# A change to a kernel

A Trainium2 kernel in raw Bass. Each change is traced through the code before it is run; then its result is given, and at the end why.

## The inputs

From the reference program:

~~~python
kernel_name = 'mk_xattn_ffn_d2_seqx_r8_1c0767'
~~~

The reference program's inputs, by name, type and shape:

~~~text
x: float32 [4, 256, 256]
ctx_512: float32 [4, 256, 64]
mask_SxS2_bk1: bool [256, 256]
mask_BxS2_bf0: bool [4, 256]
L0_xattn_W_k: float32 [64, 64]
L0_xattn_b_k: float32 [64]
L0_xattn_ln_gamma: float32 [256]
L0_xattn_ln_beta: float32 [256]
L0_ffn_gate_w: float32 [256, 8]
L0_ffn_w1: float32 [8, 256, 1024]
L0_ffn_b1: float32 [8, 1024]
L0_ffn_w2: float32 [8, 1024, 256]
L0_ffn_b2: float32 [8, 256]
L0_ffn_wd: float32 [8, 256, 32]
L0_ffn_wu: float32 [8, 32, 256]
L0_ffn_sw1: float32 [256, 1024]
L0_ffn_sb1: float32 [1024]
L0_ffn_sw2: float32 [1024, 256]
L0_ffn_sb2: float32 [256]
L0_ffn_swd: float32 [256, 32]
L0_ffn_swu: float32 [32, 256]
L1_xattn_Wq: float32 [64, 64]
L1_xattn_bq: float32 [64]
L1_xattn_Wk: float32 [64, 64]
L1_xattn_bk: float32 [64]
L1_ffn_lut: float32 [16]
L1_ffn_gate_idx: int32 [688, 256]
L1_ffn_up_idx: int32 [688, 256]
L1_ffn_down_idx: int32 [256, 688]
~~~

## The kernel

This version passes the check below. Parts that the changes do not touch are left out, as marked.

~~~python
from contextlib import ExitStack
import concourse.bass as bass
from concourse import mybir
F32 = mybir.dt.float32
F32R = mybir.dt.float32r
BF16 = mybir.dt.bfloat16
I32 = mybir.dt.int32
U32 = mybir.dt.uint32
U8 = mybir.dt.uint8
ALU = mybir.AluOpType
ACT = mybir.ActivationFunctionType
AX = mybir.AxisListType
P = 128
B, S, D = 4, 256, 256
NTOK = B * S
T = NTOK // P
HT = T // 2
DK = D // P
H = 64
E, TOPK, RANK = 8, 2, 32
# ... lines 21 to 23 left out
NF = HID // P
STEPS = NF + 1
UNITS = E + 2
UTOK = NTOK // 2
# ... lines 28 to 40 left out
CONSTS = 8 + E
TOKEN = D + TOPK
ROW = TOKEN + 1
def program(nc, t):
    xbuf = t["xbuf"]
    ctx = ExitStack()
    with ctx:
        def sb(name, shape, dt=F32):
            return ctx.enter_context(nc.sbuf_tensor(name, shape, dt))
        def sem(name):
            return ctx.enter_context(nc.semaphore(name))
        ident = sb("ident", [P, P])
        before = sb("before", [P, P], BF16)
# ... lines 54 to 62 left out
        gate_w = sb("gate_w", [P, DK, E])
        gate_parts = sb("gate_parts", [P, DK, P], F32R)
        small = sb("small", [H, NTOK])
        logitsT = small[0:2 * E, :]
        low32 = small[:, 0:UTOK]
# ... lines 68 to 74 left out
        pad_u8 = sb("pad_u8", [P, B, S], U8)
        mask_add = sb("mask_add", [P, T, S], BF16)
        xT_hi = sb("xT_hi", [P, 2, DK, UTOK], F32R)
        xT_lo = sb("xT_lo", [P, 2, DK, UTOK], F32R)
# ... lines 79 to 81 left out
        raw1 = sb("raw1", [P, STEPS, D])
        w_hi = sb("w_hi", [P, STEPS, D], F32R)
        w_lo = sb("w_lo", [P, STEPS, D], F32R)
        raw2 = sb("raw2", [P, 2, STEPS, D])
# ... lines 86 to 88 left out
        lowrank = sb("lowrank", [P, UTOK], F32R)
        low_third = sb("low_third", [P, 2, SLOTS - 2 * P])
        w_up = sb("w_up", [P, D], F32R)
# ... lines 92 to 110 left out
        ctx_sum = sb("ctx_sum", [H, B])
# ... lines 112 to 136 left out
        yb = [ctx.enter_context(nc.psum_tensor(f"yb{i}", [P, 512], F32)) for i in range(2)]
        tb = [ctx.enter_context(nc.psum_tensor(f"tb{i}", [P, 512], F32)) for i in range(2)]
        rb = ctx.enter_context(nc.psum_tensor("rb", [P, 512], F32))
        down_banks = (rb, yb[0])
        lt_banks = (rb, tb[0])
        ct_banks = (rb, tb[1])
        sc_banks = (yb[0], yb[1], tb[0], tb[0])
# ... lines 144 to 146 left out
        x_in = [sem(f"x_in{b}") for b in range(B)]
        ctx_in = sem("ctx_in")
        ln_in = sem("ln_in")
        gate_in = sem("gate_in")
# ... lines 151 to 154 left out
        raw2_in = [[sem(f"raw2_in{p}_{q}") for q in range(3)] for p in range(2)]
# ... lines 156 to 161 left out
        x_back = [sem(f"x_back{b}") for b in range(B)]
# ... lines 163 to 165 left out
        consts_ok = sem("consts_ok")
# ... lines 167 to 177 left out
        kv_sb = sem("kv_sb")
# ... lines 179 to 186 left out
        exp_ok = sem("exp_ok")
        xn_ok = sem("xn_ok")
        qk_mm = sem("qk_mm")
        qk_sb = sem("qk_sb")
        sc_mm = sem("sc_mm")
        sc_sb = sem("sc_sb")
        gate_ok = sem("gate_ok")
# ... lines 194 to 210 left out
        w_lo_ok = sem("w_lo_ok")
# ... lines 212 to 217 left out
        up_hi_ok = sem("up_hi_ok")
# ... lines 219 to 225 left out
        sm_in = sem("sm_in")
# ... lines 227 to 238 left out
        def blocks_of(shared):
            return UTOK // P if shared else SLOTS // P
        def hidden(s, shared, turn):
            if shared:
                at = turn * NF * SLOTS + s % RING * UTOK
                return h32[:, at:at + UTOK]
# ... lines 245 to 250 left out
        def u_is(u, n):
            return isinstance(u, int) and u == n
# ... lines 253 to 258 left out
        def columns_of(shared):
            return UTOK if shared else SLOTS
        @block.sync
        def _(sp):
            for b in range(B):
# ... lines 264 to 270 left out
            sp.dma_start(gate_w[:, :, :], t["gate_w"].rearrange("(k p) e -> p k e", p=P)).then_inc(gate_in, 16)
# ... lines 272 to 277 left out
            for q in range(3):
                sp.dma_start(raw2[:, 0, 3 * q:3 * q + 3, :], third(t["w2pack"], 0, q)).then_inc(raw2_in[0][q], 16)
# ... lines 280 to 286 left out
            def refill(u, src, turn):
                for q in range(3):
                    sp.wait_ge(w_lo_ok, (u - 1) * STEPS + 3 * q + 3)
                    sp.dma_start(raw1[:, 3 * q:3 * q + 3, :], third(t["w1pack"], src, q)).then_inc(raw1_in[q], 16)
                if u_is(u, 2):
                    sp.wait_ge(mm2, STEPS)
                elif not u_is(u, 1):
                    sp.wait_ge(third_mm, u - 2)
                for q in range(3):
                    sp.dma_start(raw2[:, turn, 3 * q:3 * q + 3, :], third(t["w2pack"], src, q))\
                        .then_inc(raw2_in[turn][q], 16)
            def load_rows(u, turn, reused=True):
                rows = t["xbuf"][u - 1, :, :]
                sp.wait_ge(scattered, 16 * T * TOPK)
                if u_is(u, 1):
                    sp.wait_ge(sc_mm, B)
# ... lines 303 to 308 left out
            def keep_x(half):
                ts = slice(HT * half, HT * half + HT)
                rows = t["xacc"][UTOK * half:UTOK * half + UTOK, :]
                sp.dma_start(rows.rearrange("(i p) d -> p i d", p=P), x[:, ts, :]).then_inc(x_kept, 16)
            refill(1, 1, 1)
            sp.wait_ge(xn_ok, T)
# ... lines 315 to 335 left out
            for b in range(B):
                sp.dma_start(x[:, 2 * b:2 * b + 2, :],
                             t["xacc"][S * b:S * b + S, :].rearrange("(i p) d -> p i d", p=P)).then_inc(x_back[b], 16)
            for b in range(B):
# ... lines 340 to 342 left out
            sp.wait_ge(out_done, 16 * B)
        @block.gpsimd
        def _(gp):
            gp.memset(minus_half[:, :], -0.5).then_inc(consts_ok, 1)
# ... lines 347 to 359 left out
            def inv_std(stage, b, eps):
                ts = slice(2 * b, 2 * b + 2)
                gp.wait_ge(mv_ok[stage], 2 * b + 2)
                gp.tensor_scalar(vare[:, stage, ts], mv[:, stage, ts, 1], eps, None, ALU.add).then_inc(vare_ok, 1)
                powers(stage, b)
            def inv_sim(b):
                ts = slice(2 * b, 2 * b + 2)
                gp.wait_ge(ssq_ok, 2 * b + 2)
                gp.tensor_scalar(vare[:, 1, ts], ssq[:, ts], 1.0 / S, S * 1e-6 * S * S, ALU.mult, ALU.add)\
                    .then_inc(vare_ok, 1)
                powers(1, b)
            gp.memset(ones[:, :], 1.0).then_inc(consts_ok, 1)
            gp.memset(xg[:, :, 2, :], 0.0).then_inc(consts_ok, 1)
            gp.wait_ge(consts_ok, 1)
            inv_std(0, 0, 1e-5)
            gp.iota(xn[:, :, TOKEN], pattern=[[P, T]], base=1, channel_multiplier=1,
                    allow_small_or_imprecise_dtypes=True).then_inc(consts_ok, 1)
# ... lines 377 to 380 left out
            inv_std(0, 1, 1e-5)
            for e in range(E):
                gp.memset(expert_no[:, e:e + 1], float(e)).then_inc(consts_ok, 1)
            gp.memset(up_sign[:, :], -1.0).then_inc(raw_consts, 1)
            gp.wait_ge(raw_consts, 7)
            gp.memset(round_of[0:CAP - P, 1, 0:1], 1.0).then_inc(consts_ok, 1)
            gp.memset(round_of[0:CAP - P, 1, 1:2], 0.0).then_inc(consts_ok, 1)
            gp.memset(gate_parts[:, :, :].bitcast(F32), 0.0).then_inc(consts_ok, 1)
            gp.affine_select(out=before[:, :], in_=before[:, :], compare_op=ALU.is_gt, fill=0.0,
                             base=0, pattern=[[1, P]], channel_multiplier=-1).then_inc(consts_ok, 1)
            gp.wait_ge(consts_ok, CONSTS)
# ... lines 392 to 396 left out
            gp.memset(third_at[H:P, :], -1.0).then_inc(ones_row, 1)
            gp.wait_ge(ones_row, 2)
            gp.memset(low_third[:, :, :], 0.0).then_inc(ones_row, 1)
            gp.wait_ge(ones_row, 3)
            gp.memset(lowrank[H + RANK:P, :].bitcast(F32), 1.0).then_inc(ones_row, 1)
            gp.wait_ge(ones_row, 4)
            gp.memset(up_sign[H + RANK:H + RANK + 1, :], 0.0).then_inc(ones_row, 1)
            gp.wait_ge(ones_row, 5)
            gp.memset(low_third[H + RANK:H + RANK + 1, :, :], 1.0).then_inc(ones_row, 1)
            gp.wait_ge(ones_row, 6)
            def split_lo(j, slot):
                gp.wait_ge(w_hi_ok, j + 1)
                gp.tensor_tensor(w_lo[:, slot, :], raw1[:, slot, :], w_hi[:, slot, :].bitcast(F32), ALU.subtract)\
# ... lines 410 to 430 stand in the diff
            def scatter(tile):
                for k in range(TOPK):
                    gp.indirect_dma_start(rows, bass.IndirectOffsetOnAxis(ap=put_i[:, tile, k:k + 1], axis=0),
                                          xn[:, tile, :], None, bounds_check=E * SLOTS - 1, oob_is_err=False)\
                        .then_inc(scattered, 16)
            for half in range(2):
                gp.wait_ge(put_ok, half + 1)
                gp.wait_ge(wtok_ok, half + 1)
                for tile in range(HT * half, HT * half + HT):
                    scatter(tile)
            acc_third = t["xacc"].rearrange("r (h d) -> (r h) d", d=P)
            def scatter_y(u, turn):
                gp.wait_ge(slot_ok, u)
                if not u_is(u, 1):
# ... lines 445 to 457 left out
            inv_std(3, 0, 1e-5)
            inv_std(3, 1, 1e-5)
            inv_std(4, 0, 1e-5)
            for n in range(B * NG):
# ... lines 462 to 465 left out
                if n == 0:
                    inv_std(4, 1, 1e-5)
                elif n == 3:
                    inv_std(3, 2, 1e-5)
                elif n == 4:
                    inv_std(3, 3, 1e-5)
                elif n == 8:
                    inv_std(4, 2, 1e-5)
                elif n == 13:
                    inv_std(4, 3, 1e-5)
        @block.tensor
        def _(pe):
            def keep_busy(n, bank):
                for _ in range(n):
                    pe.matmul(bank[:, S:2 * S], idle_rows[:, 0:P], idle_rows[:, :], start=True, stop=True)
            pe.wait_ge(idle_ok, 1)
            keep_busy(20, yb[1])
            pe.wait_ge(ctx_in, 32)
            def values(half):
                for j in range(HT * half, HT * half + HT):
                    mm = pe.matmul((hb[2], rb)[half][:, j * H:(j + 1) * H],
                                   ctxT[:, j * P:(j + 1) * P], projw[:, 0, :], start=True, stop=True)
                mm.then_inc(kv_mm, 1)
            def project(n):
                pe.wait_ge(ctxc_ok, 2 * n + 2)
                pe.matmul(hb[n][0:H, :], projw[0:H, 0, :], ctxc[:, n * 512:(n + 1) * 512], start=True, stop=True)\
                    .then_inc(kvT_mm, 1)
# ... lines 493 to 503 left out
            def mix(b):
                pe.wait_ge(pT_sb, b + 1)
                pe.wait_ge(kv_sb, b // 2 + 1)
                if b >= 2:
                    pe.wait_ge(outT_sb, b - 1)
                for k in range(2):
                    mm = pe.matmul(yb[b % 2][0:H, 0:S], kv[:, 2 * b + k, :], pT[:, b % 2, k, :],
                                   start=(k == 0), stop=(k == 1))
                mm.then_inc(outT_mm, 1)
            def similar(b):
                pe.wait_ge(outT_sb, b + 1)
                pe.wait_ge(kvT_sb, 1 if b == 0 else 2)
                if b == RING:
                    pe.wait_ge(sm_in, 2)
                for i in range(2):
                    mm = pe.matmul(hb[b % RING][:, i * S:(i + 1) * S], outT[:, b % 2, i * P:(i + 1) * P],
# ... lines 520 to 538 stand in the diff
            mix(2)
            transpose_p(3)
            keep_busy(3, yb[1])
            similar(2)
            mix(3)
            keep_busy(3, yb[0])
            similar(3)
            pe.wait_ge(pT_sb, B)
            pe.wait_ge(outT_sb, B)
            for w, bank in ((1, tb), (2, yb)):
                for n in range(2):
                    pe.matmul(bank[n][0:H, :], projw[:, w, :], ctxT[:, n * 512:(n + 1) * 512],
                              start=True, stop=True).then_inc(qk_mm, 1)
            def score(b):
                pe.wait_ge(qk_sb, 4)
                if b == 3:
                    pe.wait_ge(sc_sb, 3)
                for i in range(2):
# ... lines 557 to 564 stand in the diff
                        n = min(P, width - c * P)
                        mm = pe.transpose(tb[k][:, c * P:c * P + n], rows(c)[0:n, k * P:(k + 1) * P],
                                          ident[0:n, 0:n])
                mm.then_inc(xT_mm, 1)
            def token_rows(half):
                pe.wait_ge(xn_ok, HT * half + HT)
                if half:
                    pe.wait_ge(xT_lo_ok, 1)
                transpose_rows(lambda c: xn[:, HT * half + c, :], HT, UTOK)
            def logits_of(half):
                pe.wait_ge(xT_lo_ok, half + 1)
                for n in range(2 * DK):
                    k, a = n % DK, (xT_hi, xT_lo)[n // DK]
                    mm = pe.matmul(lt_banks[half][:, :], gate_parts[:, k, :], a[:, half, k, :],
# ... lines 579 to 583 left out
                    at = (HT * half + j) * P
                    mm = pe.transpose(ct_banks[half][:, j * 2 * E:(j + 1) * 2 * E], logitsT[:, at:at + P],
                                      ident[0:2 * E, 0:2 * E])
                mm.then_inc(logits_mm, 1)
            def count(half):
                pe.wait_ge(onehot_ok, half + 1)
                w = TOPK * E
                t0 = HT * half
                pe.matmul(counts[half], before[:, :], onehot[:, t0:t0 + HT, :, :].rearrange("p t k e -> p (t k e)"),
                          start=True, stop=False, skip_group_check=True)
                last = t0 + HT - 2
                for j in range(last + 1):
                    to = max(j + 1 - t0, 0)
                    src = onehot[:, j, :, :].rearrange("p k e -> p (k e)").unsqueeze(1)
# ... lines 598 to 611 stand in the diff
                if s > RING:
                    pe.wait_ge(h32_ok, u * NF + s - RING)
                elif s == RING:
                    if shared:
                        pe.wait_ge(low32_ok, u + 1)
                    else:
                        pe.wait_ge(low_third_ok, u)
                elif not u_is(u, 0):
                    pe.wait_ge(h32_ok, u * NF + s - RING + 1)
                n = columns_of(shared)
                terms = [(w, a, k) for k in range(DK) for w, a in ((w_hi, xT_hi), (w_lo, xT_hi), (w_hi, xT_lo))]
                for i, (w, a, k) in enumerate(terms):
                    mm = pe.matmul(hb[s % RING][:, 0:n], w[:, s, k * P:(k + 1) * P], a[:, turn, k, 0:n],
                                   start=(i == 0), stop=(i == len(terms) - 1))
                mm.then_inc(mm1, 1)
            def second(u, s, shared, turn, loads=None):
                if loads is not None and s % 3 == 0:
                    pe.wait_ge(raw2_in[turn][s // 3], loads)
# ... lines 630 to 634 left out
                for c in range(blocks_of(shared)):
                    rows = slice(c * P, (c + 1) * P)
                    if s > 0:
                        h, w = hidden(s - 1, shared, turn)[:, rows], raw2[:, turn, s, :]
                    else:
                        h, w = lowrank[:, rows], w_up[:, :]
                    mm = pe.matmul(yb[c // 2][:, (c % 2) * D:(c % 2 + 1) * D], h, w,
                                   start=(s == 0 and c % 2 == 0), stop=(s == STEPS - 1), skip_group_check=True)
                mm.then_inc(mm2, 1)
            def third_block(u, turn):
                if u_is(u, 1):
                    pe.wait_ge(shared_read, 2)
                else:
                    pe.wait_ge(y_read, u * 3 - 3)
                pe.wait_ge(low_third_ok, u)
                rows = slice(2 * P, SLOTS)
                for s in range(STEPS):
                    for half in range(2):
                        mm = pe.matmul(yb[1][half * H:(half + 1) * H, 0:P],
                                       hidden(s - 1, False, turn)[:, rows] if s > 0 else low_third[:, turn, :],
                                       raw2[:, turn, s, half * P:(half + 1) * P],
                                       start=(s == 0), stop=(s == STEPS - 1), skip_group_check=True)
                mm.then_inc(third_mm, 1)
            def unit(u, turn, shared=False, after_shared=False, rows=None):
                pe.wait_ge(xT_lo_ok, u + 2 if not shared or u else 1)
                loads = (u - turn) * 8 + 16
                for s in range(STEPS):
# ... lines 662 to 673 stand in the diff
                        elif u_is(u, 0):
                            pe.wait_ge(sc_sb, 2)
                        elif shared:
                            pe.wait_ge(y_read, u * 3 - 3)
                        else:
# ... lines 679 to 685 stand in the diff
                        second(u - 1, STEPS + s - LAG, after_shared, 1 - turn)
                        if s == LAG - 1 and not after_shared:
                            third_block(u - 1, 1 - turn)
                    if rows is not None and s == 5:
                        rows(u + 1, 1 - turn)
                    if u_is(u, 0):
                        if s == 0:
# ... lines 693 to 698 stand in the diff
                            score(3)
            def expert_rows(u, turn):
                pe.wait_ge(xT_lo_ok, u + 1)
                if u_is(u, 1):
                    pe.wait_ge(sc_sb, B)
                if isinstance(u, int):
                    pe.wait_ge(xg_in[turn], 48 * ((u + 1) // 2))
                else:
                    pe.wait_ge(xg_in[turn], (u + turn) * 24)
                transpose_rows(lambda c: xg[:, turn, c, :], 3, SLOTS)
            def shared_rows(u, turn):
                pe.wait_ge(xT_lo_ok, u + 1)
                transpose_rows(lambda c: xn[:, 4 + c, :], 4, UTOK)
            pe.wait_ge(ones_row, 6)
# ... lines 713 to 720 left out
            for s in range(STEPS - LAG, STEPS):
# ... lines 722 to 767 left out
            for n in range(B * NG + LAG):
                if n < B * NG:
# ... lines 770 to 772 left out
                if n % NG == 4 and n // NG + 1 < B:
                    transpose_x3(n // NG + 1)
        @block.scalar
        def _(act):
            def copy(dst, src, scale=1.0):
                return act.activation(dst, src, ACT.Copy, scale=scale)
            def pT_copy(b):
# ... lines 780 to 782 left out
                copy(pT[:, b % 2, :, :], tb[b % 2][:, :].rearrange("p (k s) -> p k s", k=2)).then_inc(pT_sb, 1)
            def outT_copy(b):
                act.wait_ge(outT_mm, b + 1)
                if b >= 2:
                    act.wait_ge(sim_mm, b - 1)
                copy(outT[:, b % 2, :], yb[b % 2][0:H, 0:S]).then_inc(outT_sb, 1)
            def exps(which, b):
                for i in range(2):
                    tile = 2 * b + i
                    act.wait_ge(nmx_ok, 2 * (which * B + b) + i + 1)
                    row = exp_rows(which, b)[:, i, :]
                    act.activation(row, row, ACT.Exp, bias=nmx[:, which, tile:tile + 1],
                                   scale=rstd[:, 3, tile:tile + 1] if which else 1.0, accum_out=esum[:, which, tile:tile + 1]).then_inc(exp_ok, 1)
            def split_hi(j, slot, u):
                act.wait_ge(raw1_in[slot // 3], u * 16 + 16)
                if not isinstance(j, int) or j >= STEPS:
                    act.wait_ge(mm1, j - STEPS + 1)
                copy(w_hi[:, slot, :], raw1[:, slot, :]).then_inc(w_hi_ok, 1)
            def squares(b):
                act.wait_ge(sim_mm, b + 1)
                for i in range(2):
                    tile = 2 * b + i
                    act.activation(exp_rows(0, b)[:, i, :], hb[b % RING][:, i * S:(i + 1) * S], ACT.Square,
                                   accum_out=ssq[:, tile:tile + 1]).then_inc(ssq_ok, 1)
            def values_copy(half):
                act.wait_ge(kv_mm, half + 1)
                tiles = slice(HT * half, HT * half + HT)
                copy(kv[:, tiles, :], (hb[2], rb)[half][:, :].rearrange("p (t h) -> p t h", h=H)[:, tiles, :])\
                    .then_inc(kv_sb, 1)
            def kvT_copy(n):
# ... lines 813 to 851 stand in the diff
                     scale=float(H) ** -0.5).then_inc(sc_sb, 1)
            def rows_hi(count, turn, width):
                act.wait_ge(xT_mm, count)
                for k in range(DK):
                    copy(xT_hi[:, turn, k, 0:width], tb[k][:, 0:width]).then_inc(xT_hi_ok, 1)
            def logits_copy(half):
                act.wait_ge(logitsT_mm, half + 1)
                copy(logitsT[:, half * UTOK:(half + 1) * UTOK], lt_banks[half][0:2 * E, :]).then_inc(logitsT_sb, 1)
            def logits_exp(half):
# ... lines 861 to 873 stand in the diff
                act.wait_ge(mm1, g + 1)
                if shared:
                    if g >= RING:
                        act.wait_ge(mm2, g - RING + 1)
                elif s == 0 and not u_is(u, 1):
                    if u_is(u, 2):
                        act.wait_ge(mm2, STEPS)
                    else:
                        act.wait_ge(third_mm, u - 2)
                if s == 0 and not u_is(u, 0):
                    act.wait_ge(mm2, u * STEPS - STEPS + 1)
                    act.wait_ge(low_ok, u)
                bank = hb[s % RING]
# ... lines 887 to 896 left out
            def up_hi(u, turn):
                act.wait_ge(raw2_in[turn][0], (u - turn) * 8 + 16)
                if not u_is(u, 0):
                    act.wait_ge(mm2, u * STEPS - STEPS + 1)
                copy(w_up[:, :], raw2[:, turn, 0, :]).then_inc(up_hi_ok, 1)
            def read_y(u, g, turn):
                act.wait_ge(mm2, g)
                if not isinstance(u, int) or u > 1:
                    act.wait_ge(y_out[0], u * 32 - 32)
                act.wait_ge(wsel_ok, u)
                for c in range(2):
                    copy(ysb[:, c, :], yb[0][:, c * D:(c + 1) * D], scale=wsel[:, turn, c:c + 1]).then_inc(y_read, 1)
                act.wait_ge(third_mm, u)
                if not isinstance(u, int) or u > 1:
                    act.wait_ge(y_out[1], u * 16 - 16)
                copy(ysb[:, 2, 0:P], yb[1][:, 0:P], scale=wsel[:, turn, 2:3]).then_inc(y_read, 1)
            def unit(u, turn, shared=False, after_shared=False, width=0):
                for s in range(STEPS):
                    g = u * STEPS + s
                    gelu(u, g, s, shared, turn)
# ... lines 917 to 932 stand in the diff
                    if s == 7 and not u_is(u, E + 1):
                        up_hi(u + 1, 1 - turn)
# ... lines 935 to 941 stand in the diff
            with act.Fori(2, E - 1, 2) as u:
                unit(u, 0, width=SLOTS)
                unit(u + 1, 1, width=SLOTS)
            unit(E, 0, width=UTOK)
            unit(E + 1, 1, shared=True)
            def x3T_copy(b):
                act.wait_ge(x3T_mm, b + 1)
                if b >= 2:
                    act.wait_ge(gu_mm, (b - 1) * NG)
                copy(xT_hi[:, b % 2, :, 0:S], tb[b % 2][:, :].rearrange("p (k s) -> p k s", k=DK)).then_inc(x3T_hi, 1)
            x3T_copy(0)
            for n in range(B * NG):
                b, f = n // NG, n % NG
                if n == 9:
                    exps(1, 2)
                    exps(1, 3)
                act.wait_ge(gu_mm, n + 1)
                act.activation(gate_of(n % RING), hb[n % RING][:, 0:S], ACT.Silu).then_inc(silu_ok, 1)
                if f == 4 and b + 1 < B:
                    x3T_copy(b + 1)
        @block.vector
        def _(dve):
# ... lines 964 to 1047 left out
                        .then_inc(lk, 1)
            def first_stats(b):
                dve.wait_ge(x_in[b], 16)
                for tile in (2 * b, 2 * b + 1):
                    stats(0, tile, x[:, tile, :])
            def first_norm(b):
                dve.wait_ge(rstd_ok[0], b + 1)
                for tile in (2 * b, 2 * b + 1):
                    normalise(0, tile, xn[:, tile, 0:D], x[:, tile, :], p_ok)
            def centre(b):
                cols = slice(b * S, (b + 1) * S)
                if b == 0:
                    dve.wait_ge(ctx_in, 32)
                own(dve.tensor_reduce(ctx_sum[:, b:b + 1], ctxT[0:H, cols], AX.X, ALU.add))
# ... lines 1062 to 1073 stand in the diff
            first_norm(2)
            first_norm(3)
            dve.wait_ge(ln_in, 32)
            def sim_rows(b):
                dve.wait_ge(rstd_ok[1], b + 1)
                for i in range(2):
                    tile = 2 * b + i
                    dve.scalar_tensor_tensor(out=exp_rows(0, b)[:, i, :], in0=hb[b % RING][:, i * S:(i + 1) * S],
                                             scalar=rstd[:, 1, tile:tile + 1], in1=gamma[:, :],
                                             op0=ALU.mult, op1=ALU.mult).then_inc(sm_in, 1)
                for i in range(2):
                    col = slice(2 * b + i, 2 * b + i + 1)
                    row = exp_rows(0, b)[:, i, :]
                    dve.wait_ge(sm_in, 2 * b + i + 1)
                    own(dve.tensor_tensor_reduce(row, row, beta[:, :], 1.0, LOWEST, ALU.add, ALU.max, mx[:, 0, col]))
                    dve.tensor_scalar(nmx[:, 0, col], mx[:, 0, col], -1.0, 0.0, ALU.mult, ALU.add).then_inc(nmx_ok, 1)
            def add_probs(which, b, stage, rows=(0, 1)):
                ts = slice(2 * b, 2 * b + 2)
                dve.wait_ge(exp_ok, 2 * (which * B + b) + 2)
# ... lines 1093 to 1099 left out
                    stats(stage, tile, x[:, tile, :])
            def norm_x(stage, b, done):
                dve.wait_ge(rstd_ok[stage], b + 1)
                for tile in (2 * b, 2 * b + 1):
                    normalise(stage, tile, xn[:, tile, 0:D], x[:, tile, :], done)
            def rows_lo(count, turn, width):
                for k in range(DK):
                    dve.wait_ge(xT_hi_ok, (count - 1) * DK + k + 1)
                    ins = dve.tensor_tensor(xT_lo[:, turn, k, 0:width], tb[k][:, 0:width],
                                            xT_hi[:, turn, k, 0:width].bitcast(F32), ALU.subtract)
                ins.then_inc(xT_lo_ok, 1)
            dve.wait_ge(lut_in, 16)
            own(dve.tensor_tensor(lut_x[:, :], lut_i[:, 0:LUTN:2], lut_i[:, 1:LUTN:2], ALU.bitwise_xor))
# ... lines 1113 to 1127 stand in the diff
                n_rt["n"] += 1
            def rt_wait():
                dve.wait_ge(rt, n_rt["n"])
            def choose(half):
                ts = slice(HT * half, HT * half + HT)
                dve.wait_ge(logits_mm, half + 1)
                dve.wait_ge(consts_ok, CONSTS)
                rts(dve.tensor_copy(logits[:, ts, :], parts[half][:, :, 0, :]))
                rt_wait()
                rts(dve.tensor_tensor(logits[:, ts, :], logits[:, ts, :], parts[half][:, :, 1, :], ALU.add))
                rt_wait()
                for tile in range(HT * half, HT * half + HT):
                    rts(dve.max(top8[:, tile, :], logits[:, tile, :]))
                rt_wait()
                for tile in range(HT * half, HT * half + HT):
                    rts(dve.max_index(topi[:, tile, :], top8[:, tile, :], logits[:, tile, :]))
                rts(dve.tensor_tensor(ldiff[:, ts, 0:E], logits[:, ts, :], top8[:, ts, 0:1].broadcast_to([P, HT, E]),
                                      ALU.subtract))
                dve.tensor_tensor(ldiff[:, ts, E:E + TOPK], top8[:, ts, 0:TOPK],
                                  top8[:, ts, 0:1].broadcast_to([P, HT, TOPK]), ALU.subtract).then_inc(ldiff_ok, 1)
                rt_wait()
                rts(dve.tensor_copy(topf[:, ts, :], topi[:, ts, 0:TOPK]))
                rt_wait()
                shape = [P, HT, TOPK, E]
                dve.tensor_tensor(onehot[:, ts, :, :], topf[:, ts, :].unsqueeze(3).broadcast_to(shape),
                                  expert_no[:, :].unsqueeze(1).unsqueeze(1).broadcast_to(shape), ALU.is_equal)\
                    .then_inc(onehot_ok, 1)
                for k in range(TOPK):
                    rts(dve.tensor_scalar(base[:, ts, k:k + 1], topf[:, ts, k:k + 1], float(SLOTS), float(k * CAP),
                                          ALU.mult, ALU.add))
            def route(half):
                ts = slice(HT * half, HT * half + HT)
                dve.wait_ge(lexp_ok, half + 1)
                rts(dve.tensor_reduce(lrs[:, ts], lexp[:, ts, 0:E], AX.X, ALU.add))
                dve.wait_ge(counts_mm, half + 1)
                dve.wait_ge(onehot_ok, half + 1)
                rts(dve.tensor_tensor(poh[:, ts, :, :], onehot[:, ts, :, :],
                                      counts[half].rearrange("p (t k e) -> p t k e", t=HT, k=TOPK), ALU.mult))
                rt_wait()
                rts(dve.reciprocal(lrs[:, ts], lrs[:, ts]))
                rts(dve.tensor_reduce(pos[:, ts, :], poh[:, ts, :, :], AX.X, ALU.add))
                rt_wait()
                dve.tensor_tensor(xn[:, ts, D:TOKEN], lexp[:, ts, E:E + TOPK],
                                  lrs[:, ts].unsqueeze(2).broadcast_to([P, HT, TOPK]), ALU.mult).then_inc(wtok_ok, 1)
                rts(dve.tensor_scalar(over[:, ts, :], pos[:, ts, :], float(CAP), BIG, ALU.is_ge, ALU.mult))
                rts(dve.tensor_tensor(put_f[:, ts, :], pos[:, ts, :], base[:, ts, :], ALU.add))
                rt_wait()
                rts(dve.tensor_tensor(put_f[:, ts, :], put_f[:, ts, :], over[:, ts, :], ALU.add))
                rt_wait()
                dve.tensor_copy(put_i[:, ts, :], put_f[:, ts, :]).then_inc(put_ok, 1)
# ... lines 1178 to 1187 left out
            def up_rows(u, turn):
                if u_is(u, 0):
                    dve.wait_ge(ones_row, 6)
                dve.wait_ge(up_hi_ok, u + 1)
                dve.scalar_tensor_tensor(out=w_up[H:P, :], in0=w_up[H:P, :].bitcast(F32), scalar=up_sign[H:P, 0:1],
                                         in1=raw2[H:P, turn, 0, :], op0=ALU.mult, op1=ALU.add).then_inc(up_ok, 1)
# ... lines 1194 to 1207 left out
            def unit(u, turn, shared=False, after_shared=False, width=0, extra=None):
                for s in range(STEPS):
                    if s == 1 and u:
                        low_rows(u, UTOK if shared else SLOTS)
                    if s in (5, 6) and u_is(u, E + 1):
# ... lines 1213 to 1216 left out
                    if s == 6 and width:
                        rows_lo(u + 3, 1 - turn, width)
                        if width == SLOTS:
                            weights_of(u + 1, 1 - turn)
                    if (s + AHEAD >= STEPS) if u == 0 else (u <= E or s + AHEAD < STEPS):
# ... lines 1222 to 1226 left out
            def add_shared(half):
                dve.wait_ge(mm2, STEPS if half == 0 else UNITS * STEPS)
                for i in range(2):
                    ts = slice(4 * half + 2 * i, 4 * half + 2 * i + 2)
                    dve.scalar_tensor_tensor(out=x[:, ts, :], in0=yb[i][:, :].rearrange("p (c d) -> p c d", c=2),
# ... lines 1232 to 1252 left out
            def weights_lo(u, s):
                j, slot = u * STEPS + s + AHEAD, (s + AHEAD) % STEPS
                dve.wait_ge(w_hi_ok, j + 1)
                if j == STEPS:
                    dve.wait_ge(w_lo_ok, STEPS)
                dve.tensor_tensor(w_lo[:, slot, :], raw1[:, slot, :], w_hi[:, slot, :].bitcast(F32), ALU.subtract)\
                    .then_inc(w_lo_ok, 1)
            def low_rows(u, n):
                dve.wait_ge(low_hi_ok, u + 1)
                dve.wait_ge(low32_ok, u + 1)
                dve.tensor_tensor(lowrank[RANK:H, 0:n], low32[RANK:H, 0:n], lowrank[RANK:H, 0:n].bitcast(F32),
                                  ALU.subtract).then_inc(low_ok, 1)
            def unit0_extra(s):
                if s == 3:
                    choose(1)
                elif s == 4:
                    route(1)
            def codes_of(job):
                def extra(s):
                    lookup(job, 2 * s)
                    lookup(job, 2 * s + 1)
                return extra
            def tail(s):
                if s < B:
                    build_mask(s)
                if s == B:
                    dead_rows()
# ... lines 1280 to 1293 stand in the diff
            unit(1, 1, after_shared=True, width=SLOTS, extra=codes_of(0))
            for u in range(2, E):
                unit(u, u % 2, width=SLOTS, extra=codes_of(u - 1))
            unit(E, 0, width=UTOK, extra=codes_of(E - 1))
            dve.wait_ge(shared_read, 2)
            unit(E + 1, 1, shared=True, extra=tail)
            norm_x(4, 0, x3n_ok)
            add_probs(1, 1, 4, (0,))
            def x3T_split(b):
                dve.wait_ge(x3T_hi, b + 1)
                dve.tensor_tensor(xT_lo[:, b % 2, :, 0:S], tb[b % 2][:, :].rearrange("p (k s) -> p k s", k=DK),
                                  xT_hi[:, b % 2, :, 0:S].bitcast(F32), ALU.subtract).then_inc(x3T_lo, 1)
            def finish(b):
# ... lines 1307 to 1311 left out
            for n in range(B * NG):
# ... lines 1313 to 1321 left out
                elif n == 2:
                    for later in range(2, B):
# ... lines 1324 to 1345 left out
                if f == 4 and b + 1 < B:
# ... lines 1347 to 1349 left out
            finish(B - 1)
def kernel(**inputs):
# ... lines 1352 to 1358 left out
    def stream(w1, w2, wd, wu, b2):
# ... lines 1360 to 1363 left out
        return (np.concatenate([low, first], axis=1).reshape(P, STEPS * D),
                np.concatenate([up, second], axis=1).reshape(P, STEPS * D))
    ffn = {n: arr("L0_ffn_" + n) for n in
           ("w1", "b1", "w2", "b2", "wd", "wu", "sw1", "sb1", "sw2", "sb2", "swd", "swu", "gate_w")}
# ... lines 1368 to 1380 left out
    arrays = {
        "x": arr("x"), "ctxT": ctxT, "projw": projw,
        "gamma": lanes(arr("L0_xattn_ln_gamma")), "beta": lanes(arr("L0_xattn_ln_beta")),
        "gate_w": ffn["gate_w"], "b1": b1, "w1pack": w1pack, "w2pack": w2pack,
# ... lines 1385 to 1393 left out
    tensors["out"] = nc.dram_tensor("out_dram", (B, S, D), F32, kind="ExternalOutput").ap()
    program(nc, tensors)
    return run_bass_kernel_spmd(nc, [arrays], core_ids=[0]).results[0]["out_dram"]
~~~

## The check

Each version is built for the chip and then run in the instruction-level simulator with its race detector on. The run must end, and the outputs must be finite and agree with the reference within bounds. A version can fail by a data race, a semaphore race, a deadlock, NaN or inf, wrong values, a read of memory that it has not written, or a refusal by the build. The simulator fills memory that was never written with NaN and refuses most reads of bytes that still belong to an earlier tile.

## Change 1, to the kernel above

~~~diff
--- before.py
+++ after.py
@@ -410,21 +410,17 @@
                     .then_inc(w_lo_ok, 1)
             inv_std(0, 2, 1e-5)
             inv_std(0, 3, 1e-5)
-            inv_sim(0)
+            for b in range(3):
+                inv_sim(b)
+            inv_std(2, 0, 1e-5)
             split_lo(0, 0)
-            inv_sim(1)
-            split_lo(1, 1)
-            inv_sim(2)
-            split_lo(2, 2)
-            inv_std(2, 0, 1e-5)
             inv_sim(3)
-            split_lo(3, 3)
             inv_std(2, 1, 1e-5)
-            split_lo(4, 4)
-            split_lo(5, 5)
+            for j in range(1, 5):
+                split_lo(j, j)
             inv_std(2, 2, 1e-5)
             inv_std(2, 3, 1e-5)
-            for j in range(6, STEPS):
+            for j in range(5, STEPS):
                 split_lo(j, j)
             gp.wait_ge(xbuf_zero, 16 * E + 16)
             rows = t["xbuf"].rearrange("e s d -> (e s) d")
@@ -520,19 +516,17 @@
                                    kvT[:, b * S:(b + 1) * S], start=True, stop=True)
                 mm.then_inc(sim_mm, 1)
             values(0)
-            keep_busy(7, yb[1])
+            values(1)
             project(0)
+            project(1)
             keep_busy(2, yb[1])
             transpose_p(0)
-            values(1)
-            keep_busy(3, yb[1])
+            keep_busy(4, yb[1])
             mix(0)
             transpose_p(1)
-            keep_busy(2, yb[1])
+            keep_busy(3, yb[1])
             similar(0)
-            keep_busy(2, yb[1])
             mix(1)
-            project(1)
             transpose_p(2)
             keep_busy(3, yb[0])
             similar(1)
@@ -557,8 +551,6 @@
                     mm = pe.matmul(sc_banks[b][:, i * S:(i + 1) * S], qT[:, b // 2, b % 2, i * P:(i + 1) * P],
                                    kT[:, b * S:(b + 1) * S], start=True, stop=True)
                 mm.then_inc(sc_mm, 1)
-            score(0)
-            score(1)
             def transpose_rows(rows, blocks, width):
                 for k in range(DK):
                     for c in range(blocks):
@@ -598,14 +590,13 @@
                     mm = pe.matmul(counts[half][:, to * w:], ones[:, :], src.broadcast_to([P, HT - to, w]),
                                    start=False, stop=(j == last), skip_group_check=True)
                 mm.then_inc(counts_mm, 1)
+            pe.wait_ge(qk_sb, 2)
+            pe.wait_ge(kv_sb, 2)
+            pe.wait_ge(consts_ok, CONSTS)
+            token_rows(0)
+            score(0)
+            score(1)
             pe.wait_ge(gate_ok, 2)
-            pe.wait_ge(consts_ok, CONSTS)
-            pe.wait_ge(kv_sb, 2)
-            pe.wait_ge(exp_ok, 4)
-            keep_busy(8, rb)
-            pe.wait_ge(xn_ok, 2)
-            keep_busy(4, rb)
-            token_rows(0)
             logits_of(0)
             def first(g, u, s, shared, turn):
                 pe.wait_ge(w_lo_ok, g + 1)
@@ -662,12 +653,10 @@
                     g = u * STEPS + s
                     first(g, u, s, shared, turn)
                     if u_is(u, 0):
-                        if s == 3:
-                            token_rows(1)
+                        if s == 1:
+                            count(0)
                         elif s == 4:
                             logits_rows(1)
-                        elif s == 5:
-                            count(1)
                     if s == LAG + 1:
                         if after_shared:
                             pe.wait_ge(shared_read, 2)
@@ -679,7 +668,7 @@
                             pe.wait_ge(y_read, u * 3 - 4)
                         second(u, 0, shared, turn, loads)
                         if u_is(u, 0):
-                            count(0)
+                            token_rows(1)
                     if s > LAG:
                         second(u, s - LAG, shared, turn, loads)
                     elif s < LAG and (not isinstance(u, int) or u > 0):
@@ -693,6 +682,8 @@
                             logits_rows(0)
                         elif s == 3:
                             logits_of(1)
+                        elif s == 4:
+                            count(1)
                         elif s == 6:
                             score(2)
                         elif s == 7:
@@ -813,39 +804,37 @@
                 act.wait_ge(kvT_mm, n + 1)
                 copy(kvT[:, n * 512:(n + 1) * 512], hb[n][0:H, :]).then_inc(kvT_sb, 1)
             values_copy(0)
+            values_copy(1)
             kvT_copy(0)
+            kvT_copy(1)
             pT_copy(0)
-            values_copy(1)
             outT_copy(0)
             pT_copy(1)
             squares(0)
             outT_copy(1)
-            kvT_copy(1)
             pT_copy(2)
             squares(1)
             outT_copy(2)
             pT_copy(3)
             exps(0, 0)
+            outT_copy(3)
             squares(2)
-            outT_copy(3)
+            exps(0, 1)
             split_hi(0, 0, 0)
             squares(3)
-            exps(0, 1)
-            split_hi(1, 1, 0)
-            act.wait_ge(gate_in, 16)
-            act.wait_ge(consts_ok, CONSTS)
-            copy(gate_parts[:, :, 0:E], gate_w[:, :, :]).then_inc(gate_ok, 1)
             for n in range(4):
                 act.wait_ge(qk_mm, n + 1)
                 if n < 2:
                     copy(qT[:, n, :, :], tb[n][0:H, :].rearrange("p (k s) -> p k s", k=2)).then_inc(qk_sb, 1)
                 else:
                     copy(kT[:, (n - 2) * 512:(n - 1) * 512], yb[n - 2][0:H, :]).then_inc(qk_sb, 1)
+            act.wait_ge(gate_in, 16)
+            act.wait_ge(consts_ok, CONSTS)
+            copy(gate_parts[:, :, 0:E], gate_w[:, :, :]).then_inc(gate_ok, 1)
+            split_hi(1, 1, 0)
             split_hi(2, 2, 0)
-            split_hi(3, 3, 0)
-            exps(0, 2)
-            for j in range(4, STEPS - 3):
-                split_hi(j, j, 0)
+            act.wait_ge(raw2_in[0][0], 16)
+            copy(w_up[:, :], raw2[:, 0, 0, :]).then_inc(up_hi_ok, 1)
             def score_copy(b):
                 act.wait_ge(sc_mm, b + 1)
                 copy(scores[:, 2 * b:2 * b + 2, :], sc_banks[b][:, :].rearrange("p (i s) -> p i s", i=2),
@@ -861,13 +850,16 @@
                 ts = slice(HT * half, HT * half + HT)
                 act.wait_ge(ldiff_ok, half + 1)
                 act.activation(lexp[:, ts, :], ldiff[:, ts, :], ACT.Exp).then_inc(lexp_ok, 1)
+            rows_hi(1, 0, UTOK)
             score_copy(0)
+            exps(0, 2)
             score_copy(1)
-            rows_hi(1, 0, UTOK)
+            logits_copy(0)
+            for j in range(3, 5):
+                split_hi(j, j, 0)
+            logits_exp(0)
             exps(0, 3)
-            logits_copy(0)
-            for j in range(6, STEPS):
-                split_hi(j, j, 0)
+            split_hi(5, 5, 0)
             act.wait_ge(bias_in, 16)
             def gelu(u, g, s, shared, turn):
                 n = columns_of(shared)
@@ -917,16 +909,15 @@
                     if u_is(u, 0):
                         if s == 3:
                             rows_hi(2, 1, UTOK)
-                            logits_exp(0)
                             logits_copy(1)
-                        elif s == 5:
+                        elif s == 4:
                             logits_exp(1)
                         elif s in (7, 8):
                             score_copy(s - 5)
                     if s == 1 and not after_shared and (not isinstance(u, int) or u > 0):
                         read_y(u - 1, u * STEPS, 1 - turn)
                     next_unit = s + AHEAD >= STEPS
-                    if not u_is(u, 0 if not next_unit else E + 1):
+                    if not next_unit or not u_is(u, E + 1):
                         split_hi(g + AHEAD, (s + AHEAD) % STEPS, u + (s + AHEAD) // STEPS)
                     if s == 6 and width:
                         rows_hi(u + 3, 1 - turn, width)
@@ -935,7 +926,6 @@
                     if u_is(u, E + 1) and s == 6:
                         exps(1, 0)
                         exps(1, 1)
-            up_hi(0, 0)
             unit(0, 0, shared=True)
             rows_hi(3, 1, SLOTS)
             unit(1, 1, after_shared=True, width=SLOTS)
@@ -1062,12 +1052,10 @@
                 dve.tensor_scalar(ctxc[:, cols], ctxT[0:H, cols], float(S), ctx_sum[:, b:b + 1], ALU.mult, ALU.subtract)\
                     .then_inc(ctxc_ok, 1)
             first_stats(0)
-            centre(0)
-            centre(1)
+            for b in range(B):
+                centre(b)
             first_norm(0)
             first_stats(1)
-            centre(2)
-            centre(3)
             first_norm(1)
             first_stats(2)
             first_stats(3)
@@ -1113,15 +1101,15 @@
             sim_rows(0)
             sim_rows(1)
             add_probs(0, 0, 2)
-            sim_rows(2)
             add_probs(0, 1, 2)
             norm_x(2, 0, xn_ok)
             norm_x(2, 1, xn_ok)
             dve.wait_ge(gate_ok, 1)
             dve.tensor_tensor(gate_parts[:, :, E:2 * E], gate_w[:, :, :], gate_parts[:, :, 0:E].bitcast(F32),
                               ALU.subtract).then_inc(gate_ok, 1)
+            sim_rows(2)
+            rows_lo(1, 0, UTOK)
             sim_rows(3)
-            rows_lo(1, 0, UTOK)
             n_rt = {"n": 0}
             def rts(ins):
                 ins.then_inc(rt, 1)
@@ -1280,14 +1268,14 @@
                 if s == 7:
                     add_probs(1, 0, 4)
             add_probs(0, 2, 2)
+            choose(0)
             up_rows(0, 0)
-            low_rows(0, UTOK)
+            route(0)
             add_probs(0, 3, 2)
             norm_x(2, 2, xn_ok)
             norm_x(2, 3, xn_ok)
-            choose(0)
+            low_rows(0, UTOK)
             rows_lo(2, 1, UTOK)
-            route(0)
             unit(0, 0, shared=True, extra=unit0_extra)
             rows_lo(3, 1, SLOTS)
             weights_of(1, 1)
~~~

### Trace

1. Hunks in order.
- Pool: `inv_sim(0..2)` and `inv_std(2, 0, ...)` move ahead of every `split_lo`. Semaphores ssq_ok, mv_ok, w_hi_ok.
- PE front: `values(1)` and `project(1)` move up and the `keep_busy` counts change. Banks hb[0..2], rb, yb, tb.
- PE: `score(0)` and `score(1)` move after `token_rows(0)`. The waits on exp_ok 4 and xn_ok 2 go, as do the rb fillers; a wait on qk_sb 2 appears.
- PE unit 0: `count(0)` moves to s==1, `token_rows(1)` to s==LAG+1, `count(1)` to the end of s==4.
- ACT front: the value copies, exps, gate copy and split_hi are reordered; the w_up copy is inlined.
- ACT after score_copy: `rows_hi(1)` comes first, with split_hi 3, 4, 5 spread out.
- ACT unit: logits_exp moves, and split_hi now runs in unit 0 for every s. The call `up_hi(0, 0)` goes.
- DVE: all four `centre` calls come early; `sim_rows(2)` moves after the gate work; `rows_lo(1)` moves ahead of `sim_rows(3)`; `choose(0)` and `route(0)` move earlier.

2. Pool against ACT: does `inv_sim(2)` ahead of `split_lo(0, 0)` close a cycle? It waits `ssq_ok` 6, that is `squares(2)`. ACT reaches it after `exps(0, 0)` and `outT_copy(3)`. `exps(0, 0)` needs nmx_ok 2 from `sim_rows(0)`, which needs rstd_ok[1] 1 from `inv_sim(0)`, already past. `outT_copy(3)` needs `mix(3)`, which follows `similar(2)` on PE; that needs outT_sb 3, given by `outT_copy(2)` earlier. No cycle. `inv_std(2, 0)` needs `add_probs(0, 0, 2)`, hence exp_ok 2 from `exps(0, 0)` and `sim_rows(1)`, hence `inv_sim(1)`, earlier on Pool.

3. PE front banks. `values(0)` writes hb[2], `values(1)` rb, `project(0)` hb[0], `project(1)` hb[1]. `similar(0)` rewrites hb[0] after kvT_sb 1, and `similar(1)` rewrites hb[1] after kvT_sb 2. `similar(2)` rewrites hb[2] long after the kv_sb 1 wait in `mix(0)`. `project(1)` needs ctxc_ok 4, and the DVE loop over `centre` waits only for `ctx_in` and its own operations. The fillers on yb[1] precede `mix(1)`; the one on yb[0] follows `similar(0)`, whose outT_sb 1 wait covers `outT_copy(0)`. These banks are ordered.

4. `token_rows(0)` writes tb[0] and tb[1]. Their last readers are the two qT copies, the first two qk_sb increments, so `pe.wait_ge(qk_sb, 2)` covers them. `score(0)` and `score(1)` write yb[0] and yb[1] after `pe.wait_ge(qk_sb, 4)`, which covers the kT copies. `logits_of(0)` writes rb; the reader of `values(1)` there is covered by kv_sb 2.

5. ACT and DVE progress. `rows_hi(1, ...)` needs xn_ok 4 from `norm_x(2, 0..1)`. These need rstd_ok[2] 2 from `inv_std(2, 1)`, which follows `inv_sim(3)` and so `squares(3)`, issued earlier on ACT. DVE then waits gate_ok 1, which ACT gives after the qk copies. `exps(0, 2)` needs `sim_rows(2)`, which precedes `rows_lo(1)` on DVE. `exps(0, 3)` needs `sim_rows(3)`, which follows `rows_lo(1)`; that needs only `rows_hi(1)`. It advances.

6. `logits_exp(0)` needs ldiff_ok 1 from `choose(0)`, which needs logits_mm 1 from `logits_rows(0)` in unit 0 at s==0. That follows `first` for s 0, which needs w_lo_ok 1. `count(0)` at s==1 needs onehot_ok 1 from the same `choose(0)`; `first` for s 1 needs w_hi_ok 2, already issued. `route(0)` then gets lexp_ok 1 and counts_mm 1. No cycle in the printed lines. `token_rows(1)` precedes `logits_of(1)` at s==3 only if LAG is at most 2; LAG and the banks of `counts` are left out.

7. What keeps the PSUM ring safe at the start of unit 0? Facts: `similar` writes `hb[b % RING]`, and the guard `if b == RING: pe.wait_ge(sm_in, 2)` waits for the two `sim_rows(0)` reads. The ring is hb[0..2]: five other full banks are named and PSUM has eight. So `similar(3)` uses hb[0], and `sim_rows(3)` reads `in0=hb[b % RING]`, that is hb[0], in two instructions that bring sm_in to 7 and 8.

8. The next writer of hb[0] is `first(0, 0, 0, ...)`: `pe.matmul(hb[s % RING][:, 0:n], ...)` with s=0, n=512, the whole bank. Its waits are `pe.wait_ge(w_lo_ok, g + 1)`, value 1. Of the branches, `s > RING` and `s == RING` fail at s=0, and `elif not u_is(u, 0)` fails at u=0. `unit` itself adds `pe.wait_ge(xT_lo_ok, ... else 1)`, value 1.

9. Does either wait imply that `sim_rows(3)` has read hb[0]? w_lo_ok 1 comes from Pool `split_lo(0, 0)`, which now even precedes `inv_sim(3)`; it needs only `split_hi(0, 0, 0)`. xT_lo_ok 1 comes from the last instruction of `rows_lo(1, 0, UTOK)`. Before the change DVE ran `sim_rows(3)` and then `rows_lo(1)`, and `sim_rows(3)` itself waits on sm_in 8 for its reduce, so xT_lo_ok 1 covered the reads. Now the order is
`sim_rows(2)`, `rows_lo(1, 0, UTOK)`, `sim_rows(3)`, so the increment fires before the reads issue.

10. Is there another path? PE waits between: pT_sb 4, outT_sb 4, qk_sb 2 and 4, kv_sb 2, consts_ok, xn_ok 4, gate_ok 2, xT_lo_ok 1, ones_row 6. xn_ok 4 and gate_ok 2 come from DVE work ahead of `sim_rows(2)`. The ACT instruction needing `sim_rows(3)` is `exps(0, 3)`; nothing PE waits on before s=0 comes from after it. The removed `exp_ok` 4 would not have covered it either. Lines 713 to 720 are left out, so an extra wait there cannot be excluded, but no printed line orders the pair.

11. Consequence: after xT_lo_ok 1, PE issues `logits_of(0)` and then the hb[0] matmul, while DVE may be reading hb[0] in `sim_rows(3)`. The PSUM page of the Trainium skill says that a TensorE write and a VectorE read of one bank and quadrant are not arbitrated and raise a collision, with readers getting wrong data. The `logits_of(0)` matmuls may give time, but no semaphore does. Does `squares(3)`, the other hb[0] reader, race as well? It reaches PE through ssq_ok, `inv_sim(3)`, `inv_std(2, 1)`, `norm_x` and xn_ok 4; ordered.

12. Remaining places. w_up is copied on ACT before `up_rows(0, 0)`, which waits up_hi_ok 1; the copy waits raw2_in[0][0] 16. `split_hi` runs for 0 to 5 outside the unit, and `g + AHEAD` must begin at 6; AHEAD is unprinted, and the old split at STEPS - 3 and 6 agrees with it.

13. Weighing: the only fault found in printed lines is the unordered hb[0] write by `first` at s=0 against the reads in `sim_rows(3)`. It holds whatever the timing as a missing order, and a race detector should report it before values matter. The deadlock suspicion rests on an unseen LAG and ranks below. The forecast is a data race on a PSUM bank.

Verdict before the run: it fails with a data race (chance of passing: 10 in 100).

### Result

The version failed with a data race.

~~~text
PsumBankConflict: PSUM bank conflict (core 0): PE WRITE(hb0) and the earlier DVE READ(hb0) both use PSUM bank 0, partitions 0-31, and nothing orders them: the earlier instruction is DVE instruction #81 and engine PE is only synchronized with DVE instructions through #79.
Prior Instruction I-3106 : DVE TensorScalarPtr out=[dt.float32@scores_set+1792:[[2048, 128], [1, 256]]] in=[dt.float32@hb0_set+256:[[512, 128], [1, 256]], dt.float32@rstd_set+15:[[40, 128], [1, 1]], dt.float32@gamma_set:[[256, 128], [1, 256]]] op0=AluOpType.mult reverse0=False op1=AluOpType.mult reverse1=False apply_transpose=False is_tensor_scalar_addr=False is_scalar_tensor_tensor=True is_tensor_tensor_scan=False negate_second_output=False  update:S[sm_in]++1
Current Instruction I-778 :  PE Matmult wait:S[w_lo_ok]>=1 out=[dt.float32@hb0_set:[[512, 128], [1, 512]]] in=[dt.float32r@xT_hi_set:[[2048, 128], [1, 512]], dt.float32r@w_hi_set:[[2304, 128], [1, 128]]] start_tensor_calc=True stop_tensor_calc=False tile_size=(128, 128) tile_position=(0, 0) 
~~~

## Trying a fix

Steps 8 to 10 found this fault. The DVE READ(hb0), instruction #81 with `update:S[sm_in]++1`, is the second read in `sim_rows(3)`; the PE WRITE(hb0) with `wait:S[w_lo_ok]>=1` is `first` at s=0. PE knows DVE only through #79. A PE wait for `sm_in` 8 supplies the order and keeps `rows_lo(1, 0, UTOK)` early.

~~~diff
--- before.py
+++ after.py
@@ -599,4 +599,5 @@
             pe.wait_ge(gate_ok, 2)
             logits_of(0)
+            pe.wait_ge(sm_in, 2 * B)
             def first(g, u, s, shared, turn):
                 pe.wait_ge(w_lo_ok, g + 1)
~~~

Each `sim_rows` raises `sm_in` twice, so 2 * B counts both hb[0] reads of `sim_rows(3)`. The wait stands after `token_rows(0)` and `logits_of(0)`, and `sim_rows(3)` needs only `rows_lo(1, 0, UTOK)` and `inv_sim(3)` before it, so no cycle closes. hb[1] and hb[2] are already covered by `xT_lo_ok` 1. The remaining risk is a hidden fault in the moved `count` and `token_rows(1)` calls, since the banks of `counts` and LAG are unprinted; passing is still the likelier outcome. Chance of passing: 77 in 100.

The patched version passed the check.

The run confirms that the wait orders the hb[0] reads of `sim_rows(3)` before `first`, and that no fault or deadlock shows behind it; the patched version was not run on a chip. The patch cures the fault. It gives up the overlap of the first unit-0 matmuls with the hb[0] reads of `sim_rows(3)`, but keeps every reordering of the change.

## Why change 1 failed

A TensorE write and a VectorE read of one bank and quadrant must be ordered: that rule stands in the message and in the PSUM page of the Trainium skill. Before the change, the DVE order of the two calls let `xT_lo_ok` cover the reads. A chip could be harmed: overlap raises `PSUM_COLLISION` and gives wrong reads, though `logits_of(0)` may hide it in time; not run.

The trace in hindsight. The forecast was right. Steps 7 to 10 decided it, with step 9 naming the swapped order.

Step 3 is false in "The fillers on yb[1] precede `mix(1)`" and "the one on yb[0]": `keep_busy(3, yb[1])` also stands before `similar(2)`, and a second yb[0] filler before `similar(3)`. The `outT_sb` 2 wait in `similar(1)` and the `outT_sb` 3 wait in `similar(2)` cover them.

Step 6 is incomplete in "`first` for s 1 needs w_hi_ok 2": its own wait is `w_lo_ok` 2, from `split_lo(1, 1)`, which waits `w_hi_ok` 2 and on Pool also follows `inv_sim(3)` and `inv_std(2, 1)`.

Step 9 misleads in "which now even precedes `inv_sim(3)`": `split_lo(0, 0)` preceded it before the change too. Its "it needs only `split_hi(0, 0, 0)`" leaves out the Pool work in front, `inv_sim(0)` to `inv_sim(2)` and `inv_std(2, 0, 1e-5)`. None of that waits for `sim_rows(3)`, so the conclusion stands.

LAG in step 6, AHEAD in step 12 and lines 713 to 720 in step 10 were unseen. The message settles step 10: no hidden wait helped. The patched version, which adds one wait, passed, so the change held no deadlock in the orders that steps 2, 5 and 6 followed.

To carry over. When a change reorders calls on one engine, check each semaphore whose increment now comes ahead of work that it used to follow: list the reads and writes in that work that another engine's conflicting access relied on it to cover, counting PSUM by bank and quadrant, and find an order that still covers them.
